# Order of the router gate and rank matmuls in the TensorE stream of the attention phase

A Trainium2 kernel in raw Bass, reviewed for correctness before it was run.

## The reference

~~~python
import numpy as np
import jax
import jax.numpy as jnp
def _softmax(x, axis=-1):
    return jax.nn.softmax(x, axis=axis)
def _gelu(x):
    return jax.nn.gelu(x, approximate=True)
def _silu(x):
    return jax.nn.silu(x)
def _sigmoid(x):
    return jax.nn.sigmoid(x)
def _layernorm(x, axis=-1, eps=1e-05):
    m = jnp.mean(x, axis=axis, keepdims=True)
    v = jnp.var(x, axis=axis, keepdims=True)
    return (x - m) / jnp.sqrt(v + eps)
def _scatter_add(tgt, idx, src, axis=0):
    return tgt.at[idx].add(src)
def _segment_sum(src, seg, n):
    return jax.ops.segment_sum(src, seg, n)
kernel_name = 'mk_xattn_ffn_d1_seqx_r2_897636'
def setup_inputs(seed: int=0):
    np.random.seed(seed)
    _w = jnp.asarray
    def _rec_inputs():
        import jax
        import jax.numpy as jnp
        _rk = jax.random.key(seed)
        x = 7.22e-05 + 1 * jax.random.normal(jax.random.fold_in(_rk, 1), (4, 1024, 1024), jnp.float32)
        _lenS = 1024 - jax.random.randint(jax.random.fold_in(_rk, 7), (4,), 0, max(1, 1024 // 4) + 1, jnp.int32)
        _lenS2 = 1024 - jax.random.randint(jax.random.fold_in(_rk, 8), (4,), 0, max(1, 1024 // 4) + 1, jnp.int32)
        _ctx_1024P = jax.random.normal(jax.random.fold_in(_rk, 11), (4, 16, 512), jnp.float32)
        _ctx_1024c = jax.random.dirichlet(jax.random.fold_in(_rk, 511), 0.3 * jnp.ones((16,), jnp.float32), (4, 1024))
        _ctx_1024t = jnp.einsum('bsk,bkd->bsd', _ctx_1024c, _ctx_1024P)
        _ctx_1024t = _ctx_1024t * jax.lax.rsqrt(jnp.mean(jnp.square(_ctx_1024t)) + 1e-12) * 0.953939
        ctx_1024 = 2.81802e-05 + 1.00001 * (_ctx_1024t + 0.3 * jax.random.normal(jax.random.fold_in(_rk, 611), (4, 1024, 512), jnp.float32))
        return (x, ctx_1024)
    x, ctx_1024 = _rec_inputs()
    def _L0_xattn_setup():
        import jax, jax.numpy as jnp
        import numpy as np
        key = jax.random.key(seed)
        ks = jax.random.split(key, 6)
        B, L, N, C, D = (8, 256, 1024, 512, 128)
        return {'teacher_logits': jax.random.normal(ks[0], (B, L, N), dtype=jnp.float32), 'teacher_features': jax.random.normal(ks[1], (B, N, C), dtype=jnp.float32), 'Wq': jax.random.normal(ks[2], (D, C), dtype=jnp.float32) * (1.0 / np.sqrt(C)), 'bq': jnp.zeros((D,), dtype=jnp.float32), 'Wk': jax.random.normal(ks[3], (D, C), dtype=jnp.float32) * (1.0 / np.sqrt(C)), 'bk': jnp.zeros((D,), dtype=jnp.float32)}
    _L0_xattn_all = _L0_xattn_setup()
    _L0_xattn_in = {k: v for k, v in _L0_xattn_all.items() if k in ('Wq', 'bq', 'Wk', 'bk')}
    del _L0_xattn_all
    def _L0_ffn_setup():
        import jax, jax.numpy as jnp
        import numpy as np
        BS, SLEN, DIM = (2, 1024, 1024)
        HIDDEN = 704
        E = 8
        TOP_K = 2
        ROUTE_SCALE = 1.0
        def _grouped_swiglu(xr, w1, w2, w3, group_sizes):
            xb = xr.astype(jnp.bfloat16)
            w1t = jnp.swapaxes(w1, 1, 2).astype(jnp.bfloat16)
            w3t = jnp.swapaxes(w3, 1, 2).astype(jnp.bfloat16)
            w2t = jnp.swapaxes(w2, 1, 2).astype(jnp.bfloat16)
            h = jax.nn.silu(jax.lax.ragged_dot(xb, w1t, group_sizes))
            h = h * jax.lax.ragged_dot(xb, w3t, group_sizes)
            return jax.lax.ragged_dot(h, w2t, group_sizes).astype(xr.dtype)
        key = jax.random.key(seed)
        ks = jax.random.split(key, 9)
        s = 0.02
        return {'x': jax.random.normal(ks[0], (BS, SLEN, DIM), jnp.float32), 'gate_w': jax.random.normal(ks[1], (E, DIM), jnp.float32) * s, 'w1': jax.random.normal(ks[2], (E, HIDDEN, DIM), jnp.float32) * s, 'w2': jax.random.normal(ks[3], (E, DIM, HIDDEN), jnp.float32) * s, 'w3': jax.random.normal(ks[4], (E, HIDDEN, DIM), jnp.float32) * s, 'sw1': jax.random.normal(ks[5], (HIDDEN, DIM), jnp.float32) * s, 'sw2': jax.random.normal(ks[6], (DIM, HIDDEN), jnp.float32) * s, 'sw3': jax.random.normal(ks[7], (HIDDEN, DIM), jnp.float32) * s, 'expert_bias': jnp.zeros((E,), jnp.float32)}
    _L0_ffn_all = _L0_ffn_setup()
    _L0_ffn_in = {k: v for k, v in _L0_ffn_all.items() if k in ('gate_w', 'w1', 'w2', 'w3', 'sw1', 'sw2', 'sw3', 'expert_bias')}
    del _L0_ffn_all
    return {'x': x, 'ctx_1024': ctx_1024, 'L0_xattn_Wq': _L0_xattn_in['Wq'], 'L0_xattn_bq': _L0_xattn_in['bq'], 'L0_xattn_Wk': _L0_xattn_in['Wk'], 'L0_xattn_bk': _L0_xattn_in['bk'], 'L0_ffn_gate_w': _L0_ffn_in['gate_w'], 'L0_ffn_w1': _L0_ffn_in['w1'], 'L0_ffn_w2': _L0_ffn_in['w2'], 'L0_ffn_w3': _L0_ffn_in['w3'], 'L0_ffn_sw1': _L0_ffn_in['sw1'], 'L0_ffn_sw2': _L0_ffn_in['sw2'], 'L0_ffn_sw3': _L0_ffn_in['sw3'], 'L0_ffn_expert_bias': _L0_ffn_in['expert_bias']}
def reference(x, ctx_1024, L0_xattn_Wq, L0_xattn_bq, L0_xattn_Wk, L0_xattn_bk, L0_ffn_gate_w, L0_ffn_w1, L0_ffn_w2, L0_ffn_w3, L0_ffn_sw1, L0_ffn_sw2, L0_ffn_sw3, L0_ffn_expert_bias):
    import jax
    import jax.numpy as jnp
    def _L0_xattn_ref(teacher_logits, teacher_features, Wq, bq, Wk, bk):
        import jax, jax.numpy as jnp
        import numpy as np
        query = jnp.einsum('bnc,dc->bnd', teacher_features, Wq) + bq
        key = jnp.einsum('bnc,dc->bnd', teacher_features, Wk) + bk
        energy = jnp.einsum('bnd,bmd->bnm', query, key)
        attention = jax.nn.softmax(energy, axis=-1)
        x_m = jnp.einsum('bln,bmn->blm', teacher_logits, attention)
        return x_m
    def _L0_ffn_ref(x, gate_w, w1, w2, w3, sw1, sw2, sw3, expert_bias):
        import jax, jax.numpy as jnp
        import numpy as np
        BS, SLEN, DIM = (2, 1024, 1024)
        HIDDEN = 704
        E = 8
        TOP_K = 2
        ROUTE_SCALE = 1.0
        def _grouped_swiglu(xr, w1, w2, w3, group_sizes):
            xb = xr.astype(jnp.bfloat16)
            w1t = jnp.swapaxes(w1, 1, 2).astype(jnp.bfloat16)
            w3t = jnp.swapaxes(w3, 1, 2).astype(jnp.bfloat16)
            w2t = jnp.swapaxes(w2, 1, 2).astype(jnp.bfloat16)
            h = jax.nn.silu(jax.lax.ragged_dot(xb, w1t, group_sizes))
            h = h * jax.lax.ragged_dot(xb, w3t, group_sizes)
            return jax.lax.ragged_dot(h, w2t, group_sizes).astype(xr.dtype)
        bs, slen, dim = x.shape
        xt = x.reshape(bs * slen, dim)
        scores = jax.nn.sigmoid((xt @ gate_w.T).astype(jnp.float32))
        _, sel = jax.lax.top_k(scores + expert_bias[None, :], TOP_K)
        top_scores = jnp.take_along_axis(scores, sel, axis=1) * ROUTE_SCALE
        sel_flat = sel.reshape(-1)
        num_tokens_per_expert = jnp.zeros((E,), jnp.int32).at[sel_flat].add(1)
        order = jnp.argsort(sel_flat, stable=True)
        scores_sorted = top_scores.reshape(-1)[order].astype(x.dtype)
        tok_idx = order // TOP_K
        routed_in = xt[tok_idx] * scores_sorted[:, None]
        routed_out = _grouped_swiglu(routed_in, w1, w2, w3, num_tokens_per_expert)
        shared = jax.nn.silu(xt @ sw1.T) * (xt @ sw3.T) @ sw2.T
        out = shared.at[tok_idx].add(routed_out)
        return out.reshape(bs, slen, dim)
    x = x + _L0_xattn_ref(_layernorm(x, axis=-1), ctx_1024, L0_xattn_Wq, L0_xattn_bq, L0_xattn_Wk, L0_xattn_bk)
    x = x + _L0_ffn_ref(_layernorm(x, axis=-1), L0_ffn_gate_w, L0_ffn_w1, L0_ffn_w2, L0_ffn_w3, L0_ffn_sw1, L0_ffn_sw2, L0_ffn_sw3, L0_ffn_expert_bias)
    return x
_drawn_inputs = setup_inputs
def setup_inputs(seed=0):
    import zlib
    import numpy as np
    out = dict(_drawn_inputs(seed))
    spreads = {'L0_xattn_bq': (0.0, 0.1), 'L0_xattn_bk': (0.0, 0.1), 'L0_ffn_expert_bias': (0.0, 0.1)}
    factors = {}
    for name, (base, spread) in spreads.items():
        noise = np.random.default_rng([zlib.crc32(name.encode()), seed]).standard_normal(out[name].shape)
        drawn = base * np.exp(spread * noise) if base else spread * noise
        out[name] = jnp.asarray(drawn.astype(out[name].dtype))
    for name, factor in factors.items():
        out[name] = (out[name] * factor).astype(out[name].dtype)
    return out
~~~

## The kernel before

This version passed the check below.

Parts that the change does not touch are left out, as marked.

~~~python
from contextlib import ExitStack
import numpy as np
import concourse.bass as bass
import concourse.mybir as mybir
from concourse.alu_op_type import AluOpType as ALU
F32 = mybir.dt.float32
F32R = mybir.dt.float32r
BF16 = mybir.dt.bfloat16
I32 = mybir.dt.int32
U32 = mybir.dt.uint32
ACT = mybir.ActivationFunctionType
AX = mybir.AxisListType.X
P = 128
B, L, D = 4, 1024, 1024
TOK = B * L
NT = TOK // P
C, DH = 512, 128
CC = C // P
DC = D // P
BT = L // P
E, HID = 8, 704
HALF = HID // 2
HC = -(-HID // P)
HTAIL = HID - (HC - 1) * P
TOPK = 2
REG = TOK + P
ET = TOPK * TOK // P + E - 1
IDLE = E - 1
GROWS = E * REG + IDLE * P
EPS = 1e-5
DMA_RING = 8192
GROUP = 512
class Count:
    def __init__(self, ctx, nc, name, per=1, first=0, lead=24):
        self.sem = ctx.enter_context(nc.semaphore(name))
# ... lines 36 to 43 left out
class Loads:
    def __init__(self, ctx, nc, name, n=1, first=0, lead=4):
        self.sems = [ctx.enter_context(nc.semaphore(f"{name}{p}")) for p in (0, 1)]
# ... lines 47 to 88 left out
def build(nc, x, ctxt, wq, wk, bq, bk, gate_w, ebias, w13, w2, sw13, sw2, out):
    xt_d = nc.dram_tensor("xt_d", [NT, P, D], F32, kind="Internal").ap()
    x1_d = nc.dram_tensor("x1_d", [TOK, D], F32, kind="Internal").ap()
    rows_d = nc.dram_tensor("rows_d", [GROWS, D], BF16, kind="Internal").ap()
    y_d = nc.dram_tensor("y_d", [ET * P, D], BF16, kind="Internal").ap()
    q_d, k_d = (nc.dram_tensor(n, [NT, P, P], F32, kind="Internal").ap() for n in ("q_d", "k_d"))
    with ExitStack() as ctx:
        def keep(name, shape, dt):
            return ctx.enter_context(nc.sbuf_tensor(name, shape, dt))
        kept = {
# ... lines 99 to 102 left out
            "before": keep("before", [P, P], BF16),
            "gw": keep("gw", [P, DC, E], F32),
            "eb": keep("eb", [P, E], F32),
            "index8": keep("index8", [P, E], F32),
# ... lines 107 to 110 left out
            "spare": ctx.enter_context(nc.semaphore("spare")),
# ... lines 112 to 116 left out
        with ExitStack() as first:
            keys = [first.enter_context(nc.sbuf_tensor(n, [P, 2 * L], F32R)) for n in ("k_h", "k_l")]
            expd = first.enter_context(nc.sbuf_tensor("expd", [P, L], F32))
            qf = [first.enter_context(nc.sbuf_tensor(f"qf{p}", [P, P], F32)) for p in (0, 1)]
# ... lines 121 to 127 left out
class ExpertWeights:
    DMAS = 4
    def __init__(self, nc, ctx, place, w13, w2):
# ... lines 131 to 136 left out
        self.tail = ctx.enter_context(nc.sbuf_tensor("wd_tail", [HTAIL, 2, D], BF16))
        self.d_w = [ctx.enter_context(nc.semaphore(f"d_we{p}")) for p in (0, 1)]
# ... lines 139 to 146 left out
class SharedWeights:
    def __init__(self, nc, ctx, place, sw13, sw2, xt_d):
        def sb(name, shape, dt):
            return ctx.enter_context(nc.sbuf_tensor(name, shape, dt))
# ... lines 151 to 185 left out
def project(nc, sems, kept, keys, qf, d_q, expd, ctxt, weights, biases, outs, gate_w, ebias, rows_d):
    with ExitStack() as ctx:
        def sb(name, shape, dt):
            return ctx.enter_context(nc.sbuf_tensor(name, shape, dt))
        def pair(name, shape, dt):
            return [sb(f"{name}{p}", shape, dt) for p in (0, 1)]
        NG = TOK // GROUP
# ... lines 193 to 198 left out
        acc = [ctx.enter_context(nc.psum_tensor(f"acc{p}", [P, 2, GROUP], F32)) for p in (0, 1)]
        zeros = sb("idle_zeros", [P, D], BF16)
        d_const = sems.enter_context(nc.semaphore("d_const"))
        d_idle = sems.enter_context(nc.semaphore("d_idle"))
        c_const = sems.enter_context(nc.semaphore("c_const"))
        d_first = sems.enter_context(nc.semaphore("d_first"))
        c_first = sems.enter_context(nc.semaphore("c_first"))
        d_w = sems.enter_context(nc.semaphore("d_w"))
        c_w = sems.enter_context(nc.semaphore("c_w"))
# ... lines 208 to 213 left out
        with nc.Block() as block:
# ... lines 215 to 238 left out
            def _(eng):
# ... lines 240 to 244 left out
                def step(now, on):
# ... lines 246 to 250 left out
                    if "idle" in on:
                        eng.dma_start(kept["gw"][:], gate_w).then_inc(d_const, 16)
                        eng.dma_start(kept["eb"][:], ebias.broadcast_to([P, E])).then_inc(d_const, 16)
                        eng.wait_ge(c_const, 1)
# ... lines 255 to 332 left out
def attention(nc, sems, kept, keys, qf, d_q, expd, att_l, weights, x, q_d, k_d, x1_d, xt_d, rows_d):
    with ExitStack() as ctx:
        def sb(name, shape, dt):
            return ctx.enter_context(nc.sbuf_tensor(name, shape, dt))
        def ps(name, shape, dt):
            return ctx.enter_context(nc.psum_tensor(name, shape, dt))
# ... lines 339 to 343 left out
        dest_all, seen = kept["dest_all"], kept["seen"]
        before, gw, eb, index8, region, eps, half_neg = (
            kept[n] for n in ("before", "gw", "eb", "index8", "region", "eps", "half_neg"))
        kf = pair("kf", [P, P], F32)
        q_h, q_l = pair("q_h", [P, P], F32R), pair("q_l", [P, P], F32R)
# ... lines 349 to 357 left out
        x2 = pair("x2", [P, D], F32)
        x2t = sb("x2t", [P, DC, P], F32)
        bs = [pair("bs0", [P, 2, 6], F32), pair("bs1", [P, 2, 6], F32)]
        mv = [pair("mv0", [P, 2], F32), pair("mv1", [P, 2], F32)]
# ... lines 362 to 380 left out
        t_ps = ps("t_ps", [P, L], F32)
        gate_ps, rank_ps = t_ps[:, 0:E], t_ps[:, E:2 * E]
        d_x, d_xr = Loads(sems, nc, "d_x"), Loads(sems, nc, "d_xr")
        d_k = Loads(sems, nc, "d_k", first=BT)
# ... lines 385 to 396 left out
        p_x2t = count("p_x2t")
        a_x2t = count("a_x2t")
        p_gate = count("p_gate")
        v_gcopy = count("v_gcopy")
        a_sig = count("a_sig")
# ... lines 402 to 416 left out
        K_LEAD = 2 * BT + 2
        E_LEAD = BT + 2
# ... lines 419 to 422 left out
        with nc.Block() as block:
            @block.sync
            def _(eng):
                for s in (d_x, d_xr, d_k):
                    s.prime(eng)
                def step(now, on):
# ... lines 429 to 432 left out
                    if "st2" in on:
                        t = now - 2
                        a_x2t.wait(eng, t.at)
                        d_x2t.inc(eng.dma_start(xt_d[t.at], x2t[:].rearrange("p c n -> p (c n)")), t)
                    if "xr" in on:
                        t = now
# ... lines 439 to 499 left out
            def _(eng):
                for s in (a_xth, a_x2t, a_sig, a_disp, a_qh, a_kh, a_exp, a_att, a_atth):
                    s.prime(eng)
                def step(now, on):
# ... lines 504 to 529 left out
                    if "ta" in on:
# ... lines 531 to 533 left out
                        a_atth.inc(eng.copy(columns(att_h, t), t_ps[:].rearrange("p (c n) -> p c n", n=P)))
                    if "x2t" in on:
                        t = now - 1
                        p_x2t.wait(eng, t.at)
                        p_gate.wait(eng, t.at - 1)
                        d_x2t.wait(eng, t - 1)
                        a_x2t.inc(eng.copy(x2t[:], t_ps[:]))
                    if "sm" in on:
                        t = now + E_LEAD - 1
                        v_inv.wait(eng, t.at)
                        p_att.wait(eng, t.at - 1)
                        a_att.inc(eng.activation(att[:], expd[:], ACT.Copy, scale=rinv[t.par][:]))
                    if "k" in on:
                        t = now + K_LEAD
                        d_k.wait(eng, t)
                        p_en.wait(eng, t.at - BT - 1)
                        a_kh.inc(eng.copy(k_h[:, bass.ts(t.at & (2 * BT - 1), P)], kf[t.par][:]))
                    if "q" in on:
                        t = now + E_LEAD + 1
                        d_q.wait(eng, t)
                        p_en.wait(eng, t.at - 2)
                        a_qh.inc(eng.copy(q_h[t.par][:], qf[t.par][:]))
                pipeline(eng, {"k": (K_LEAD, BT, NT), "q": (E_LEAD + 1, 0, NT), "xt": (1, 0, NT),
                               "ta": (E_LEAD - 2, 0, NT), "sm": (E_LEAD - 1, 0, NT), "mm_last": (-1, 0, NT),
                               "sig": (-2, 0, NT), "x2t": (-1, 0, NT), "disp": (-3, 0, NT), "sent": (-4, 0, NT)}, step)
            @block.vector
            def _(eng):
                for s in (v_xstat, v_xn, v_xtl, v_x1, v_x2, v_gcopy, v_route, v_rcopy, v_dest,
                          v_max, v_inv, v_attl, d_x1, d_x2t):
                    s.prime(eng)
                def stats(src, i, t, counts, k0):
                    for h in (0, 1):
                        counts.inc(eng.bn_stats(bs[i][t.par][:, h, :], src[:, h * 512:(h + 1) * 512]))
                    counts.wait(eng, t.at, k0 + 2)
                    settled(eng, spare)
                    counts.inc(eng.bn_aggr(mv[i][t.par][:], bs[i][t.par][:].rearrange("p a b -> p (a b)")))
                def normalize(dst, src, i, t, counts):
                    counts.inc(eng.tensor_scalar(dst, src, mv[i][t.par][:, 0:1], rstd[i][t.par][:, 0:1],
                                                 ALU.subtract, ALU.mult))
                def step(now, on):
                    if "x1" in on:
                        t = now - 1
                        p_mm.wait(eng, t.at)
                        d_x1.wait(eng, t - 1)
                        g_rstd[1].wait(eng, t.at - 2, 1)
                        d_xr.wait(eng, t)
                        v_x1.inc(eng.tensor_tensor(x1[:], o_ps[t.par][:], xr[:], ALU.add))
                    if "gcopy" in on:
                        t = now - 2
                        p_gate.wait(eng, t.at)
                        a_sig.wait(eng, t.at - 2)
                        v_gcopy.inc(eng.tensor_copy(logit[t.par][:], gate_ps))
                    if "rcopy" in on:
                        t = now - 3
                        p_rank.wait(eng, t.at)
                        v_rcopy.inc(eng.tensor_copy(rank[t.par][:], rank_ps))
                    if "x1" in on:
                        t = now - 1
                        v_x1.wait(eng, t.at, 1)
                        stats(x1, 1, t, v_x1, 1)
                    if "xt" in on:
                        t = now + 1
                        a_xth.wait(eng, t.at)
                        v_xtl.inc(eng.tensor_tensor(xnt_l[t.par][:].rearrange("p c n -> p (c n)"), t_ps[:],
                                                    xnt_h[t.par][:].rearrange("p c n -> p (c n)").bitcast(F32),
                                                    ALU.subtract))
                    if "sm" in on:
                        t = now + E_LEAD - 1
                        p_en.wait(eng, t.at)
                        a_exp.wait(eng, t.at - 2)
                        v_max.inc(eng.tensor_reduce(nmax[t.par][:], energies(t, "mm_last" in on)[:], AX, ALU.max, negate=True))
                    if "x1" in on:
                        t = now - 1
                        g_rstd[1].wait(eng, t.at)
                        p_x2t.wait(eng, t.at - 2)
                        a_disp.wait(eng, t.at - 2)
                        normalize(x2[t.par][:], x1[:], 1, t, v_x2)
                    if "dest" in on:
                        t = now - 3
                        p, n = t.par, 0
                        def dlink(ins):
                            nonlocal n
                            n += 1
                            v_dest.inc(ins)
                            v_dest.wait(eng, t.at, n)
                        v_rcopy.wait(eng, t.at)
                        if "sent" in on:
                            d_disp.wait(eng, t - 2)
                        dlink(eng.tensor_tensor(seen[1 - p][:], seen[p][:], mask[p][:], ALU.add))
                        dlink(eng.tensor_tensor(rank[p][:], rank[p][:], region[:], ALU.add))
                        for k in range(TOPK):
                            dlink(eng.tensor_tensor_reduce(junk[p][:, 0:E], one_hot[k][p][:], rank[p][:], 1.0,
                                                           0.0, ALU.mult, ALU.add, destf[p][:, k:k + 1]))
                        dlink(eng.tensor_copy(dest_all[:, t.at, :], destf[p][:]))
                        eng.tensor_copy(dest[0][p][:], destf[p][:, 0:1])
                        dlink(eng.tensor_copy(dest[1][p][:], destf[p][:, 1:2]))
                    if "sm" in on:
                        t = now + E_LEAD - 1
                        a_exp.wait(eng, t.at)
                        a_att.wait(eng, t.at - 2)
                        v_inv.inc(eng.reciprocal(rinv[t.par][:], rsum[t.par][:]))
                    if "ta" in on:
                        t = now + E_LEAD - 2
                        a_atth.wait(eng, t.at)
                        v_attl.inc(eng.tensor_tensor(columns(att_l, t), t_ps[:].rearrange("p (c n) -> p c n", n=P),
                                                     columns(att_h, t).bitcast(F32), ALU.subtract))
                    if "xs" in on:
                        t = now + 2
                        d_x.wait(eng, t)
                        g_rstd[0].wait(eng, t.at - 2, 1)
                        stats(xs[t.par], 0, t, v_xstat, 0)
                    if "route" in on:
                        t = now - 2
                        p, n = t.par, 0
                        def link(ins=None):
                            nonlocal n
                            if ins:
                                n += 1
                                v_route.inc(ins)
                            v_route.wait(eng, t.at, n)
                        a_sig.wait(eng, t.at)
                        a_disp.wait(eng, t.at - 2)
                        link(eng.tensor_scalar(score[p][:], sig_e[p][:], 1.0, None, ALU.add))
                        link(eng.reciprocal(score[p][:], score[p][:]))
                        link(eng.tensor_tensor(sel[p][:], score[p][:], eb[:], ALU.add))
                        settled(eng, spare)
                        link(eng.max(top[p][:], sel[p][:]))
                        settled(eng, spare)
                        link(eng.max_index(top_i[p][:], top[p][:], sel[p][:]))
                        link(eng.tensor_copy(top_e[p][:], top_i[p][:, 0:TOPK]))
                        for k in range(TOPK):
                            link(eng.tensor_scalar(one_hot[k][p][:], index8[:], top_e[p][:, k:k + 1], None,
                                                   ALU.is_equal))
                        p_rank.wait(eng, t.at - 2)
                        link(eng.tensor_tensor(mask[p][:], one_hot[0][p][:], one_hot[1][p][:], ALU.add))
                        for k in range(TOPK):
                            link(eng.tensor_tensor_reduce(junk[p][:, 0:E], one_hot[k][p][:], score[p][:], 1.0,
                                                          0.0, ALU.mult, ALU.add, wsc[p][:, k:k + 1]))
                    if "xn" in on:
                        t = now + 2
                        g_rstd[0].wait(eng, t.at)
                        p_xt.wait(eng, t.at - 1)
                        normalize(xn[:], xs[t.par][:], 0, t, v_xn)
                pipeline(eng, {"x1": (-1, 0, NT), "gcopy": (-2, 0, NT), "rcopy": (-3, 0, NT),
                               "xt": (1, 0, NT), "ta": (E_LEAD - 2, 0, NT),
                               "sm": (E_LEAD - 1, 0, NT), "mm_last": (-1, 0, NT), "xs": (2, 0, NT), "route": (-2, 0, NT),
                               "dest": (-3, 0, NT), "sent": (-5, 0, NT), "xn": (2, 0, NT)}, step)
            @block.tensor
            def _(eng):
                for s in (p_xt, p_mm, p_x2t, p_gate, p_rank, p_en, p_att):
                    s.prime(eng)
                def transposes(src):
                    for c in range(DC):
                        ins = eng.transpose(t_ps[:, c * P:(c + 1) * P], src[:, c * P:(c + 1) * P], ident_f[:])
                    return ins
                def sums(t, chunks):
                    parity = t.at & BT
                    for c in chunks:
                        for xt, at in ((xnt_h, att_h), (xnt_h, att_l), (xnt_l, att_h)):
                            for h in (0, 1):
                                ins = eng.matmul(o_ps[t.par][:, h * 512:(h + 1) * 512], xt[t.par][:, c, :],
                                                 at[:, parity + c, h * 512:(h + 1) * 512],
                                                 start=(c == 0 and xt is xnt_h and at is att_h),
                                                 stop=(c == DC - 1 and xt is xnt_l))
                    return ins
                def copied(now, on):
                    if "ta_last" in on:
                        v_attl.wait(eng, now.at + E_LEAD - 3)
                    if "x2t_last" in on:
                        v_gcopy.wait(eng, now.at - 2)
                    if "rank_last" in on:
                        v_rcopy.wait(eng, now.at - 3)
                def step(now, on):
                    if "xt" in on:
                        t = now + 1
                        v_xn.wait(eng, t.at)
                        copied(now, on)
                        p_xt.inc(transposes(xn))
                    if "mm" in on:
                        t = now
                        v_xtl.wait(eng, t.at)
                        v_attl.wait(eng, t.at | (BT - 1))
                        v_x1.wait(eng, t.at - 2, 1)
                        sums(t, range(0, 3))
                    if "ta" in on:
                        t = now + E_LEAD - 2
                        a_att.wait(eng, t.at)
                        if "xt" in on:
                            v_xtl.wait(eng, now.at + 1)
                        else:
                            copied(now, on)
                        p_att.inc(transposes(att))
                    if "mm" in on:
                        sums(now, range(3, 6))
                    if "x2t" in on:
                        t = now - 1
                        v_x2.wait(eng, t.at)
                        if "ta" in on:
                            v_attl.wait(eng, now.at + E_LEAD - 2)
                        elif "xt" in on:
                            v_xtl.wait(eng, now.at + 1)
                        else:
                            copied(now, on)
                        p_x2t.inc(transposes(x2[t.par]))
                    if "mm" in on:
                        p_mm.inc(sums(now, range(6, DC)))
                    if "rank" in on:
                        t = now - 2
                        v_route.wait(eng, t.at)
                        v_dest.wait(eng, t.at - 1, 1)
                        if "x2t" in on:
                            a_x2t.wait(eng, t.at + 1)
                        else:
                            copied(now, on)
                        eng.matmul(rank_ps, before[:], mask[t.par][:], start=True, stop=False)
                        p_rank.inc(eng.matmul(rank_ps, ones_b[:], seen[t.par][:], start=False, stop=True))
                    if "x2t" in on:
                        t = now - 1
                        a_x2t.wait(eng, t.at)
                        for c in range(DC):
                            ins = eng.matmul(gate_ps, x2t[:, c, :], gw[:, c, :], start=(c == 0),
                                             stop=(c == DC - 1))
                        p_gate.inc(ins)
                    if "en" in on:
                        t = now + E_LEAD
                        g_ql.wait(eng, t.at)
                        g_kl.wait(eng, t.at | (BT - 1))
                        a_exp.wait(eng, t.at - 1 if "mm" in on else t.at - 2)
                        to = energies(t, "mm" in on)
                        base = (t.at & BT) * P
                        for q, k in ((q_h, k_h), (q_h, k_l), (q_l, k_h)):
                            for h in (0, 1):
                                ins = eng.matmul(to[:, h * 512:(h + 1) * 512], q[t.par][:],
                                                 k[:, bass.ds(base + h * 512, 512)],
                                                 start=(q is q_h and k is k_h), stop=(q is q_l))
                        p_en.inc(ins)
                pipeline(eng, {"xt": (1, 0, NT), "mm": (0, 0, NT), "ta": (E_LEAD - 2, 0, NT),
                               "ta_last": (E_LEAD - 3, 0, NT), "x2t": (-1, 0, NT), "x2t_last": (-2, 0, NT),
                               "rank": (-2, 0, NT), "rank_last": (-3, 0, NT),
                               "en": (E_LEAD, 0, NT)}, step)
def plan(nc, sems, ctx, kept, cnt, table, rows_d):
    def sb(name, shape, dt):
        return ctx.enter_context(nc.sbuf_tensor(name, shape, dt))
    zeros = sb("zeros", [P, D], BF16)
    cnt_i = sb("cnt_i", [P, E], I32)
    rows_i = sb("rows_i", [P, 2, E], I32)
    tiles = sb("tiles", [P, E], F32)
    ends = sb("ends", [P, E], F32)
    base = sb("base", [P, E], F32)
    moved = sb("moved", [P, E], F32)
    step = sb("step", [P, E], F32)
    part = sb("part", [P, NT * TOPK], F32)
    slot = [sb(f"slot{p}", [P, NT * TOPK], F32) for p in (0, 1)]
    index = sb("index", [1, ET], F32)
    past = sb("past", [1, ET, E], F32)
    past_tiles = sb("past_tiles", [1, ET, E], F32)
    expert, first, offset, start = (sb(n, [1, ET], F32) for n in ("expert", "first", "offset", "start"))
    s_pool = sems.enter_context(nc.semaphore("s_pool"))
    s_cnt = sems.enter_context(nc.semaphore("s_cnt"))
    s_v = sems.enter_context(nc.semaphore("s_v"))
    s_tail = sems.enter_context(nc.semaphore("s_tail"))
    def pool(eng):
        eng.iota(index[:], pattern=[[1, ET]], base=0, channel_multiplier=0,
                 allow_small_or_imprecise_dtypes=True).then_inc(s_pool, 1)
        eng.iota(base[:], pattern=[[REG, E]], base=0, channel_multiplier=0,
                 allow_small_or_imprecise_dtypes=True).then_inc(s_pool, 1)
        eng.memset(zeros[:], 0.0).then_inc(s_pool, 1)
    def tensor(eng):
        eng.matmul(cnt, kept["ones_b"][:], kept["seen"][NT % 2][:], start=True, stop=True).then_inc(s_cnt, 1)
    def vector(eng):
        n = 0
        def link(ins):
            nonlocal n
            n += 1
            ins.then_inc(s_v, 1)
            eng.wait_ge(s_v, n)
        eng.wait_ge(s_cnt, 1)
        eng.wait_ge(s_pool, 3)
        link(eng.tensor_scalar(cnt_i[:], cnt, float(P - 1), None, ALU.add))
        link(eng.tensor_tensor(rows_i[:, 1, :], cnt, base[:], ALU.add))
        link(eng.tensor_scalar(rows_i[:, 0, :], cnt_i[:], P.bit_length() - 1, None, ALU.arith_shift_right))
        link(eng.tensor_copy(tiles[:], rows_i[:, 0, :]))
        link(eng.tensor_copy(ends[:, 0:1], tiles[:, 0:1]))
        for e in range(1, E):
            link(eng.tensor_tensor(ends[:, e:e + 1], ends[:, e - 1:e], tiles[:, e:e + 1], ALU.add))
        of_tiles = index[:].unsqueeze(2).broadcast_to([1, ET, E])
        link(eng.tensor_tensor(past[:], of_tiles, ends[0:1, :].unsqueeze(1).broadcast_to([1, ET, E]), ALU.is_ge))
        link(eng.tensor_reduce(expert[:], past[:], AX, ALU.add))
        link(eng.tensor_tensor(past_tiles[:], past[:], tiles[0:1, :].unsqueeze(1).broadcast_to([1, ET, E]),
                               ALU.mult))
        link(eng.tensor_reduce(first[:], past_tiles[:], AX, ALU.add))
        link(eng.tensor_tensor(offset[:], index[:], first[:], ALU.subtract))
        link(eng.tensor_scalar(start[:], expert[:], float(REG), None, ALU.mult))
        link(eng.scalar_tensor_tensor(table[:, 0, :], offset[:], float(P), start[:], ALU.mult, ALU.add))
        link(eng.tensor_scalar(table[:, 1, :], expert[:], float(E - 1), None, ALU.min))
        link(eng.tensor_copy(kept["ends"][:], ends[0:1, :]))
        assert n == TABLE
        link(eng.tensor_tensor(moved[:], ends[:], tiles[:], ALU.subtract))
        link(eng.scalar_tensor_tensor(moved[:], moved[:], float(P), base[:], ALU.mult, ALU.subtract))
        link(eng.tensor_copy(step[:, 0:1], moved[:, 0:1]))
        link(eng.tensor_tensor(step[:, 1:E], moved[:, 1:E], moved[:, 0:E - 1], ALU.subtract))
        dest = kept["dest_all"][:].rearrange("p t k -> p (t k)")
        link(eng.tensor_copy(slot[0][:], dest))
        for e in range(E):
            a, b = e % 2, 1 - e % 2
            link(eng.tensor_scalar(part[:], dest, float(e * REG), step[:, e:e + 1], ALU.is_ge, ALU.mult))
            link(eng.tensor_tensor(slot[b][:], slot[a][:], part[:], ALU.add))
        link(eng.tensor_copy(kept["slot_all"][:].rearrange("p t k -> p (t k)"), slot[E % 2][:]))
    def sync(eng):
        eng.wait_ge(s_v, 2)
        for e in range(E):
            row = eng.value_load(rows_i[0:1, 1, e:e + 1], min_val=e * REG, max_val=e * REG + TOK)
            eng.dma_start(rows_d[bass.ds(row, P), :], zeros[:]).then_inc(s_tail, 16)
        eng.wait_ge(s_tail, 16 * E)
    TABLE = 5 + E - 1 + 9
    def planned(eng):
        eng.wait_ge(s_v, TABLE)
    return {"pool": pool, "tensor": tensor, "vector": vector, "sync": sync, "planned": planned}
def routed(nc, sems, kept, weights, ahead, rows_d, y_d):
    with ExitStack() as ctx:
        def sb(name, shape, dt):
            return ctx.enter_context(nc.sbuf_tensor(name, shape, dt))
        def pair(name, shape, dt):
            return [sb(f"{name}{p}", shape, dt) for p in (0, 1)]
        def count(name, **kw):
            return Count(sems, nc, name, **kw)
        ident_b = kept["ident_b"]
        wu, wd, wd_tail = weights.up, weights.down, weights.tail
        table = sb("table", [1, 2, ET], I32)
        g = pair("g", [P, D], BF16)
        gt = pair("gt", [P, DC, P], BF16)
        sil = sb("sil", [P, HID], F32)
        h = pair("h", [P, HID], BF16)
        ht = pair("ht", [P, HC, P], BF16)
        y = pair("y", [P, D], BF16)
        up_ps = ctx.enter_context(nc.psum_tensor("up_ps", [P, 4, 512], F32))
        down_ps = ctx.enter_context(nc.psum_tensor("down_ps", [P, D], F32))
        gt_ps = ctx.enter_context(nc.psum_tensor("gt_ps", [P, DC, P], BF16))
        ht_ps = ctx.enter_context(nc.psum_tensor("ht_ps", [P, DC, P], BF16))
        steps = plan(nc, sems, ctx, kept, down_ps[:, 0:E], table, rows_d)
        g_w = sems.enter_context(nc.semaphore("g_w"))
        d_g, d_y = Loads(sems, nc, "d_g"), Loads(sems, nc, "d_y")
        p_gt = count("p_gt")
        a_gt = count("a_gt")
        p_up = count("p_up")
        a_sil = count("a_sil", per=2)
        v_h = count("v_h", per=2)
        p_ht = count("p_ht")
        v_ht = count("v_ht", per=2)
        p_dn = count("p_dn")
        a_y = count("a_y")
        v_y = count("v_y")
        with nc.Block() as block:
            @block.gpsimd
            def _(eng):
                steps["pool"](eng)
                p_gt.wait(eng, 1)
                weights.load(eng, 1)
                steps["planned"](eng)
                for e in range(E):
                    if e >= 2:
                        last = eng.value_load(kept["ends"][0:1, e - 2:e - 1], min_val=0, max_val=ET)
                        eng.wait_ge(p_dn.sem, last + p_dn.lead)
                        settled(eng, kept["spare"])
                        weights.load(eng, e)
                    weights.wait(eng, e)
                    eng.sem_inc(g_w, 1)
            @block.sync
            def _(eng):
                for s in (d_g, ahead.d_raw, ahead.d_xt):
                    s.prime(eng)
                steps["sync"](eng)
                steps["planned"](eng)
                def step(now, on):
                    if "g" in on:
                        t = now + 3
                        p_gt.wait(eng, t.at - 2)
                        settled(eng, kept["spare"])
                        row = eng.value_load(table[0:1, 0, bass.ds(t.at, 1)], min_val=0, max_val=GROWS - P)
                        d_g.inc(eng.dma_start(g[t.par][:], rows_d[bass.ds(row, P), :]), t)
                    if "y" in on:
                        t = now - 1
                        a_y.wait(eng, t.at)
                        v_y.wait(eng, t.at)
                        d_y.inc(eng.dma_start(y_d[bass.ts(t.at, P), :], y[t.par][:]), t)
                    if "raw" in on:
                        ahead.load(eng, now - 6)
                pipeline(eng, {"g": (3, 0, ET), "y": (-1, 0, ET), "raw": (-6, 0, DC)}, step)
                for t in (0, 1):
                    ahead.load_rows(eng, Tile(0, t))
                    ahead.load(eng, Tile(DC // 2, t))
                for t in (ET - 2, ET - 1):
                    d_y.wait(eng, Tile(t // 2, t % 2))
            @block.scalar
            def _(eng):
                for s in (a_gt, a_sil, a_y, ahead.a_hi):
                    s.prime(eng)
                def step(now, on):
                    if "gt" in on:
                        t = now + 1
                        p_gt.wait(eng, t.at)
                        p_up.wait(eng, t.at - 2)
                        a_gt.inc(eng.copy(gt[t.par][:], gt_ps[:]))
                    if "up" in on:
                        t = now
                        p_up.wait(eng, t.at)
                        for i in (0, 1):
                            v_h.wait(eng, t.at - 1, i + 1)
                            a_sil.inc(eng.activation(sil[:, i * HALF:(i + 1) * HALF], up_ps[:, i, 0:HALF], ACT.Silu))
                    if "y" in on:
                        t = now - 1
                        p_dn.wait(eng, t.at)
                        d_y.wait(eng, t - 2)
                        a_y.inc(eng.copy(y[t.par][:, 0:512], down_ps[:, 0:512]))
                    if "wh" in on:
                        ahead.high(eng, now - 8)
                pipeline(eng, {"gt": (1, 0, ET), "up": (0, 0, ET), "y": (-1, 0, ET), "wh": (-8, 0, DC)}, step)
            @block.vector
            def _(eng):
                for s in (v_h, v_ht, v_y, d_y, ahead.v_lo):
                    s.prime(eng)
                steps["vector"](eng)
                def step(now, on):
# ... lines 957 to 1028 left out
def shared(nc, sems, kept, ahead, x1_d, y_d, out):
    with ExitStack() as ctx:
        def sb(name, shape, dt):
            return ctx.enter_context(nc.sbuf_tensor(name, shape, dt))
# ... lines 1033 to 1047 left out
        up_ps = ctx.enter_context(nc.psum_tensor("sup_ps", [P, 4, 512], F32))
        down_ps = ctx.enter_context(nc.psum_tensor("sdown_ps", [P, D], F32))
        t_ps = ctx.enter_context(nc.psum_tensor("st_ps", [P, D], F32))
# ... lines 1051 to 1216 left out
def kernel(x, ctx_1024, L0_xattn_Wq, L0_xattn_bq, L0_xattn_Wk, L0_xattn_bk, L0_ffn_gate_w, L0_ffn_w1, L0_ffn_w2,
# ... lines 1218 to 1235 left out
    for name, a in inputs.items():
        args.append(nc.dram_tensor(f"in_{name}", a.shape, mybir.dt.from_np(a.dtype), kind="ExternalInput").ap())
    out = nc.dram_tensor("out", [NT, P, D], F32, kind="ExternalOutput").ap()
# ... lines 1239 to 1242 left out
~~~

## The change

The change reorders TensorE's work at the end of each attention trip. The eight gate matmuls for tile `now - 1` are issued as soon as ScalarE has copied the transposed `x2`, before the two rank matmuls for tile `now - 2`. The logits should then reach VectorE and the sigmoid earlier, and the gate no longer stands behind `v_route` and `v_dest`. The waits, operands and results of both groups stay the same.

~~~diff
--- before.py
+++ after.py
@@ -736,8 +736,15 @@
                             copied(now, on)
                         p_x2t.inc(transposes(x2[t.par]))
                     if "mm" in on:
                         p_mm.inc(sums(now, range(6, DC)))
+                    if "x2t" in on:
+                        t = now - 1
+                        a_x2t.wait(eng, t.at)
+                        for c in range(DC):
+                            ins = eng.matmul(gate_ps, x2t[:, c, :], gw[:, c, :], start=(c == 0),
+                                             stop=(c == DC - 1))
+                        p_gate.inc(ins)
                     if "rank" in on:
                         t = now - 2
                         v_route.wait(eng, t.at)
                         v_dest.wait(eng, t.at - 1, 1)
@@ -746,15 +753,8 @@
                         else:
                             copied(now, on)
                         eng.matmul(rank_ps, before[:], mask[t.par][:], start=True, stop=False)
                         p_rank.inc(eng.matmul(rank_ps, ones_b[:], seen[t.par][:], start=False, stop=True))
-                    if "x2t" in on:
-                        t = now - 1
-                        a_x2t.wait(eng, t.at)
-                        for c in range(DC):
-                            ins = eng.matmul(gate_ps, x2t[:, c, :], gw[:, c, :], start=(c == 0),
-                                             stop=(c == DC - 1))
-                        p_gate.inc(ins)
                     if "en" in on:
                         t = now + E_LEAD
                         g_ql.wait(eng, t.at)
                         g_kl.wait(eng, t.at | (BT - 1))
~~~

## The check

The check is the build for the chip, then a run in the instruction-level simulator with its race detector on. The run must end, and the outputs must be finite and agree with the reference within bounds. The ways it can end:

A. it passes
B. a data race: two accesses to the same memory (SBUF, PSUM or DRAM) that nothing orders, a PSUM bank conflict among them
C. a semaphore race: a wait that different increments can meet, or an increment or clear that is not ordered with a wait and can change what the wait sees
D. deadlock or hang: instructions wait on each other for ever, whether the build finds the cycle, the simulator stops, or the run times out
E. NaN or inf turns up in an output or on the way
F. wrong values: finite, but they differ from the reference by more than the check allows
G. a read of memory that was never written or still holds another tile's data, or an access out of bounds
H. the build refuses the kernel: no space, an operand or instruction that the hardware rules do not allow, or a check of the builder such as low-precision accumulation
I. the chip stops the program with an error

## The review, before the run

**What moved.** Both groups write `t_ps`: `gate_ps, rank_ps = t_ps[:, 0:E], t_ps[:, E:2 * E]`. `t_ps` is [128, 1024] fp32, so two banks. Gate takes bytes 0–31 and rank bytes 32–63 of each partition. The columns are disjoint, but both lie in the first bank, over all four quadrants.

**Accumulation bits.** Each group opens with `start=True`, which clears the written-bits of the whole bank. The eight gate matmuls finish before rank's clear, and rank's second matmul directly follows its first. The groups do not interleave and clearing bits keeps data, so the sums are right in either order.

**Deadlock.** With `x2t` on, rank already waited for `a_x2t.wait(eng, t.at + 1)`, which is tile `now - 1`. The gate's `a_x2t.wait(eng, t.at)` names the same tile. Gate gains no wait, and it no longer sits behind `v_route.wait` and `v_dest.wait`. `v_route(now-2)` needs `a_sig(now-2)`, hence the gate of PE trip `now-1`, which is already issued. No cycle appears.

**Counts.** `p_gate` and `p_rank` still rise once per tile, in tile order, from one engine. Edge trips:
- At `now = 1` only gate runs.
- At `now = NT + 1` only rank runs. It goes through `copied`, which waits for `v_gcopy(NT - 1)`.

**SBUF reuse.** All safe:
- `x2t` is overwritten only after `p_gate.wait(eng, t.at - 1)`.
- `mask` is overwritten only after `p_rank.wait(eng, t.at - 2)`.
- `seen` is guarded by `v_dest(t.at - 1, 1)` and `v_rcopy`.

**Whole-tile reuse of `t_ps`.** The next transposes wait in `copied` for `v_gcopy(now-2)` and `v_rcopy(now-3)`, which cover the previous trip's gate and rank. This is unchanged.

**Bank sharing between gate's reader and rank's writer.** This place deserves the least trust. In the old order one PE trip issued rank and then gate. VectorE's next trip runs `gcopy` first, behind `p_gate.wait(eng, t.at)`. PE matmuls complete in order, so that wait also covered rank. Both PE writes to the bank were therefore over before VectorE read either slice.

In the new order, take `now = 2`:
- PE runs gate for tile 1 and raises `p_gate`.
- PE then waits for `v_route(0)`, `v_dest(-1)` (primed) and `a_x2t(1)`, and writes `rank_ps` for tile 0.
- VectorE produced `v_route(0)` in its own trip 2. In trip 3 its `x1` waits for `p_mm(2)`, which PE raises before gate.
- `gcopy` then waits for `p_gate(1)` and `a_sig(-1)`, and reads `gate_ps`.

Nothing makes `gcopy(1)` wait for `p_rank(0)`; that wait stands in `rcopy`, the following instruction. Nothing makes rank wait for `v_gcopy(1)` either: at `now = 2`, `copied` names `v_gcopy(0)`, not `v_gcopy(1)`, and with `x2t` on, rank takes the `a_x2t` branch, not `copied`. VectorE can read bank 0 while TensorE writes bank 0 in the same partitions. The pattern repeats at every trip from 2 to `NT`.

The Trainium skill's PSUM page says a TensorE write and a VectorE read of one bank and quadrant at the same time collide even at disjoint columns, and that ordering must be kept by bank rather than by address. The surrounding code keeps that rule elsewhere. In `routed`, ScalarE copies `down_ps[:, 0:512]`, exactly one bank, and each 352-column half of `up_ps` has its own bank.

**The reverse pair.** `rcopy` waits for `p_rank`, which now follows gate in PE order, so it cannot meet the gate's writes.

**Numerics.** Operands and order within each group are unchanged. The bytes do not overlap, so the simulator's values would likely still be right. Only a check by bank sees the fault. A pass would need a detector that compares exact bytes, or one that reports only actual overlap in time.

A 0.15, B 0.79, C 0.01, D 0.02, E 0.005, F 0.01, G 0.005, H 0.005, I 0.005

Forecast: B

## The result

The version failed with a data race.

~~~text
PsumBankConflict: PSUM bank conflict (core 0): DVE READ(t_ps) and the earlier PE WRITE(t_ps) both use PSUM bank 6, partitions 0-31, and nothing orders them: the earlier instruction is PE instruction #562 and engine DVE is only synchronized with PE instructions through #560. Two engines may not access one 2048-byte PSUM bank within the same 32-partition quadrant at the same time, reads included and whether or not their bytes overlap (here partitions 0-127 on PE and 0-127 on DVE): the bank is one single-ported RAM per partition and the hardware does not arbitrate. On trn2 the NEFF runs to completion and NRT reports TRAINIUM_NC_ERROR_TYPE_PSUM_COLLISION (NRT_EXEC_COMPLETED_WITH_ERR, code 1004), a colliding read can return corrupted data and a colliding Activation or DVE write is mostly dropped; measured for every pairing of a PE write, an Activation read or write and a DVE read or write in one block, clean across quadrants and across banks. Order the two with a semaphore wait, or put them on different banks. (neuron-cc's scheduler fences such pairs, in a pass concourse does not run; Tile serializes the accesses to each PSUM bank.)
Prior Instruction I-4754 :  PE Matmult out=[dt.float32@t_ps_set+8:[[1024, 128], [1, 8]]] in=[dt.bfloat16@seen0_set:[[8, 128], [1, 8]], dt.bfloat16@ones_b_set:[[128, 128], [1, 128]]] start_tensor_calc=False stop_tensor_calc=True tile_size=(128, 128) tile_position=(0, 0)  update:S[p_rank]++1
Current Instruction I-2854 : DVE TensorCopy wait:S[a_sig]>=24 out=[dt.float32@logit1_set:[[8, 128], [1, 8]]] in=[dt.float32@t_ps_set:[[1024, 128], [1, 8]]]  update:S[v_gcopy]++1
~~~

## The repair

A later version passed the same check. Against the failing version:

~~~diff
--- before.py
+++ after.py
@@ -575,18 +575,20 @@
                         t = now - 1
                         p_mm.wait(eng, t.at)
                         d_x1.wait(eng, t - 1)
                         g_rstd[1].wait(eng, t.at - 2, 1)
                         d_xr.wait(eng, t)
                         v_x1.inc(eng.tensor_tensor(x1[:], o_ps[t.par][:], xr[:], ALU.add))
                     if "gcopy" in on:
                         t = now - 2
                         p_gate.wait(eng, t.at)
+                        if "rcopy" in on:
+                            p_rank.wait(eng, t.at - 1)
                         a_sig.wait(eng, t.at - 2)
                         v_gcopy.inc(eng.tensor_copy(logit[t.par][:], gate_ps))
                     if "rcopy" in on:
                         t = now - 3
                         p_rank.wait(eng, t.at)
                         v_rcopy.inc(eng.tensor_copy(rank[t.par][:], rank_ps))
                     if "x1" in on:
                         t = now - 1
                         v_x1.wait(eng, t.at, 1)
~~~

## Why

`gate_ps, rank_ps = t_ps[:, 0:E], t_ps[:, E:2 * E]` puts both results into the first 2 KiB bank of `t_ps`, over all 128 partitions. The tool calls that bank 6. VectorE reads the gate columns in `gcopy`, and its only wait on TensorE there is `p_gate.wait(eng, t.at)`.

**Before the change.** A TensorE trip issued the two rank matmuls and then the eight gate matmuls. TensorE finishes matmuls in order, so the `p_gate` increment on the last gate matmul also meant that rank's writes were over. No line stated that order; it followed from the position of the two blocks.

**After the change.** The same trip issues gate, raises `p_gate`, and then writes `rank_ps`. With `x2t` on, rank waits for `v_route`, `v_dest` and `a_x2t`, none of which follows the coming `gcopy`. VectorE's wait for `p_rank` stands in `rcopy`, one instruction after the read. So TensorE may write the bank while VectorE reads it.

**The message matches this.**
- The prior instruction writes `t_ps_set+8` from `seen0_set` and `ones_b_set`, does not start its group but ends it, and raises `p_rank`. It is the second rank matmul.
- The current instruction copies `t_ps_set` into `logit1_set` and raises `v_gcopy`. It is `gcopy`.
- VectorE is "only synchronized with PE instructions through #560", and the write is #562. If numbers run without gaps over matmuls, #560 is the last gate matmul, which carries `p_gate`, and #561 and #562 are the rank pair.

In VectorE trip 3, `gcopy` handles tile 1 and asks for `a_sig.wait(eng, -1)`. Rank in TensorE trip 2 handles tile 0. `logit1`, `seen0` and the wait for 24 fit those trips if a primed count stands at its `lead`, which defaults to 24. The body of `Count` is left out, so the trip is likely rather than proved.

**The repair.** It adds two lines to `gcopy`:

`if "rcopy" in on:`
`p_rank.wait(eng, t.at - 1)`

Here `t = now - 2`, so the wait names tile `now - 3`. TensorE runs that rank directly after the gate of tile `now - 2`. It is also the tile for which `rcopy` waits next. The guard drops the wait at `now = 2`, where TensorE trip 1 ran a gate but no rank. At `now = NT + 2`, `gcopy` is off and `rcopy` has its own wait.

This cures the fault. `p_rank` is raised by the last rank matmul, so the read starts only when both writes are done. TensorE's next write to the bank goes through `copied`, which waits for `v_gcopy` and `v_rcopy`. The new wait closes no cycle, because the `v_route` and `v_dest` values that this rank needs come from VectorE's previous trip. The run of the repaired version passed.

Both added lines belong to the cure; the other lines in that diff are context. Putting the rank block back before gate would restore the version that passed. Giving rank a bank of its own should also serve, if one is free (not run).

The repair makes the logits wait for rank again. How much of the intended gain remains is not shown by any run.

## On a chip

Yes, it can do harm on a chip: the Trainium skill's PSUM page measures a TensorE write against a VectorE read of one bank and quadrant, when the two overlap in time, as `PSUM_COLLISION` with status 1004 and mostly wrong data for the reader, even at disjoint columns. Here the read feeds the routing logits, so a corrupted value could send tokens to the wrong experts. How often the short rank matmuls would really meet the copy in time is not shown.

## The review in hindsight

The review forecast B and named the pair that the tool reported. The deciding step was "Nothing makes `gcopy(1)` wait for `p_rank(0)`; that wait stands in `rcopy`, the following instruction." It came from asking what `p_gate` had covered in the old order, and not only whether each moved block kept its own waits.

It also looked at the other direction and checked rank's branch: "with `x2t` on, rank takes the `a_x2t` branch, not `copied`."

The review kept 0.15 for a pass, in case the detector compared exact bytes or actual overlap in time. The message settles that: it reports the pair "whether or not their bytes overlap" and because "nothing orders them". There is no real flaw in the reasoning.

## What to carry to other kernels

When two producer blocks on one engine change places, list every consumer that waits only for the block that used to come last. Its wait may also have covered the other block through in-order completion, and that cover is lost without any wait line being edited. For PSUM, make the list by bank and quadrant rather than by column: the Trainium skill's PSUM page asks for ordering by bank, and the run above refused two unordered accesses to disjoint columns of one bank.
